# A change to a kernel

A Trainium2 kernel in Tile. Each change is traced through the code before it is run; then its result is given, and at the end why.

## The inputs

From the reference program:

~~~python
kernel_name = 'mk_recurrent_d2_jaxref_r8_415e50'
~~~

The reference program's inputs, by name, type and shape:

~~~text
L0_attn_x: float32 [8, 512, 128]
L0_attn_Wg: float32 [128, 128]
L0_attn_bg: float32 [128]
L0_attn_Wv: float32 [128, 128]
L0_attn_bv: float32 [128]
L0_attn_Wd: float32 [128, 128]
L0_attn_bd: float32 [128]
L0_ffn_macro_w: float32 [128, 4]
L0_ffn_micro_w: float32 [4, 128, 2]
L0_ffn_gate_w: float32 [8, 128, 256]
L0_ffn_up_w: float32 [8, 128, 256]
L0_ffn_down_w: float32 [8, 256, 128]
L1_attn_Wq: float32 [128, 128]
L1_attn_bq: float32 [128]
L1_attn_Wk: float32 [128, 128]
L1_attn_bk: float32 [128]
L1_attn_Wv: float32 [128, 128]
L1_attn_bv: float32 [128]
L1_attn_Wo: float32 [128, 128]
L1_attn_bo: float32 [128]
L1_ffn_gate_w: float32 [8, 128]
L1_ffn_w1: float32 [8, 128, 128]
L1_ffn_w2: float32 [8, 128, 128]
L1_ffn_w3: float32 [8, 128, 128]
L1_ffn_w1s: float32 [1, 128, 128]
L1_ffn_w2s: float32 [1, 128, 128]
L1_ffn_w3s: float32 [1, 128, 128]
~~~

## The kernel

This version passes the check below.

~~~python
from contextlib import ExitStack
import concourse.bass as bass
import concourse.tile as tile
from concourse import mybir
from concourse.masks import make_identity
from concourse._compat import with_exitstack
F32 = mybir.dt.float32
F32R = mybir.dt.float32r
F16 = mybir.dt.float16
I32 = mybir.dt.int32
AF = mybir.ActivationFunctionType
ALU = mybir.AluOpType
AX = mybir.AxisListType
PSUM = bass.MemoryType.PSUM
DRAM = bass.MemoryType.DRAM
P = 128
B = 8
S = 512
C = S // P
PARTS = ((0, 4), (4, 4))
ALL = 1000
PLAN = (
    ("pA", 4), ("const", 1), ("pA", ALL), ("pB", 4), ("wgu", 1), ("pB", ALL),
    ("f0A", ALL), ("rA", ALL), ("rB", ALL), ("late", ALL),
    ("mA", ALL), (("f0B", "sA"), (2, 3)), ("sA", ALL), ("f0B", ALL), ("mB", ALL), (("f1A", "sB"), (1, 2)),
    ("f1A", ALL), ("sB", ALL), ("f1B", ALL), ("aA", ALL), ("zA", ALL), ("aB", ALL), ("zB", ALL),
)
E0 = 4
E1 = 8
CLIPPED = "tile index compared with clipped cumulative counts, computed on chip"
@with_exitstack
def kernel_body(
    ctx: ExitStack,
    tc: tile.TileContext,
    x: bass.AP,
    wp0: bass.AP,
    wr0: bass.AP,
    wgu: bass.AP,
    wdn: bass.AP,
    wp1: bass.AP,
    wvo: bass.AP,
    wr1: bass.AP,
    w13: bass.AP,
    w2s: bass.AP,
    bcol: bass.AP,
    bo: bass.AP,
    out: bass.AP,
):
    nc = tc.nc
    cst = ctx.enter_context(tc.tile_pool(name="cst", bufs=1))
    per = ctx.enter_context(tc.tile_pool(name="per", bufs=1))
    wk = ctx.enter_context(tc.tile_pool(name="wk", bufs=2))
    sm = ctx.enter_context(tc.tile_pool(name="sm", bufs=1))
    dr = ctx.enter_context(tc.tile_pool(name="dr", bufs=1, space=DRAM))
    ps = ctx.enter_context(tc.tile_pool(name="ps", bufs=1, space=PSUM))
    BANKS = {"f": 4, "m": 2, "a": 2}
    def bank(kind, shape):
        return ps.tile(shape, F32, tag=kind, name="ps_" + kind, bufs=BANKS[kind])
    def ring(shape):
        return wk.tile(shape, F32, tag="ring", name="ring", bufs=9)
    XB = [per.tile([P, C, P], F32, name="x", tag=f"x{b}") for b in range(B)]
    def load_x(b):
        nc.sync.dma_start(out=XB[b], in_=x[b].rearrange("(c p) d -> p c d", p=P))
    def load(src, shape, name):
        t = cst.tile(shape, F32, name=name)
        nc.sync.dma_start(out=t, in_=src)
        return t
    def split(src, cols, name, eng, raw_tile, chunk=512):
        hi = cst.tile([P, cols], F32R, name=name + "h", tag=name + "h")
        lo = cst.tile([P, cols], F32R, name=name + "l", tag=name + "l")
        raws = []
        for c0 in range(0, cols, chunk):
            c1 = min(cols, c0 + chunk)
            raw = raw_tile([P, chunk])
            nc.sync.dma_start(out=raw[:, 0 : c1 - c0], in_=src[:, c0:c1])
            raws.append((c0, c1, raw))
        def parts():
            for c0, c1, raw in raws:
                nc.scalar.copy(hi[:, c0:c1], raw[:, 0 : c1 - c0])
                eng.tensor_tensor(
                    lo[:, c0:c1], raw[:, 0 : c1 - c0], hi[:, c0:c1], ALU.subtract
                )
        return hi, lo, parts
    x1d = dr.tile([B, P, C, P], F32, name="x1d")
    load_x(0)
    load_x(1)
    WR0 = cst.tile([P, P], F32, name="WR0")
    nc.scalar.dma_start(out=WR0, in_=wr0)
    BC = cst.tile([P, 6], F32, name="BC")
    nc.scalar.dma_start(out=BC, in_=bcol)
    load_x(2)
    load_x(3)
    WP0h, WP0l, wp0_parts = split(wp0, 3 * P, "WP0", nc.vector, ring)
    for b in range(4, B):
        load_x(b)
    WGUh, WGUl, wgu_parts = split(wgu, E0 * 1024, "WGU", nc.gpsimd, ring)
    WDN = load(wdn, [P, 2 * E1 * P], "WDN")
    ident = cst.tile([P, P], F32, name="ident")
    make_identity(nc, ident)
    mhalf = cst.tile([P, 16], F32, name="mhalf")
    nc.gpsimd.memset(mhalf, -0.5)
    ii = cst.tile([P, 40], I32, name="ii")
    nc.gpsimd.iota(ii, pattern=[[1, 40]], base=0, channel_multiplier=0)
    lowt = ring([P, P])
    nc.gpsimd.memset(lowt, 1.0)
    nc.gpsimd.affine_select(
        out=lowt, in_=lowt, compare_op=ALU.is_gt, fill=0.0, base=0,
        pattern=[[1, P]], channel_multiplier=-1,
    )
    zero = cst.tile([P, P + 3], F32, name="zero")
    nc.vector.memset(zero, 0.0)
    ones16 = cst.tile([P, P], F16, name="ones16")
    nc.vector.memset(ones16, 1.0)
    ones = cst.tile([P, 8], F32, name="ones")
    nc.vector.memset(ones, 1.0)
    smask = {}
    for E in (E0, E1):
        m = cst.tile([P, E, 16], F32, name=f"smask{E}")
        nc.vector.memset(m, 1.0)
        nc.vector.memset(m[:, :, 0:1], 0.0)
        smask[E] = m
    iof = cst.tile([P, 40], F32, name="iof")
    sli = cst.tile([P, 48], I32, name="sli")
    nc.gpsimd.iota(sli, pattern=[[P, 48]], base=0, channel_multiplier=1)
    slot = cst.tile([P, 48], F32, name="slot")
    ltri = cst.tile([P, P], F16, name="ltri")
    caus = cst.tile([P, P], F32, name="caus")
    pref = cst.tile([P, 8], F32, name="pref")
    hb = cst.tile([P, 2], F32, name="hb")
    def constants():
        nc.vector.tensor_copy(iof, ii)
        nc.vector.tensor_copy(slot, sli)
        nc.vector.tensor_copy(ltri, lowt)
        nc.vector.tensor_tensor(caus, lowt, ident, ALU.add)
        nc.vector.tensor_scalar(pref, iof[:, 0:8], -1.0, 8.0, ALU.mult, ALU.add)
        nc.vector.tensor_scalar(hb, BC[:, 0:2], 0.5, None, ALU.mult)
        wp0_parts()
    def layernorm(src, rows, nt):
        st = sm.tile([P, nt, 6], F32, tag="st", name="st", bufs=4)
        mv = sm.tile([P, nt, 2], F32, tag="mv", name="mv", bufs=4)
        for i in range(nt):
            nc.vector.bn_stats(out=st[:, i, :], in_=src[:, i, :])
        for i in range(nt):
            nc.vector.bn_aggr(out=mv[:, i, :], in_=st[:, i, :])
        ve = sm.tile([P, nt], F32, tag="ve", name="ve", bufs=4)
        nc.vector.tensor_scalar(ve, mv[:, :, 1], 1e-5, None, ALU.add)
        rs = sm.tile([P, nt], F32, tag="rs", name="rs", bufs=4)
        nc.gpsimd.tensor_tensor(rs, ve, mhalf[:, 0:nt], ALU.pow)
        nm = sm.tile([P, nt], F32, tag="nm", name="nm", bufs=4)
        nc.vector.scalar_tensor_tensor(nm, mv[:, :, 0], -1.0, rs, ALU.mult, ALU.mult)
        for i in range(nt):
            nc.scalar.activation(
                rows[:, i, 0:P], src[:, i, :], AF.Identity, bias=nm[:, i : i + 1],
                scale=rs[:, i : i + 1],
            )
    def transposed(rows, fu, kind):
        tp = bank(kind, [P, S])
        for i in range(C):
            nc.tensor.transpose(tp[:, i * P : (i + 1) * P], rows[:, i, 0:P], ident)
        nc.scalar.copy(fu, tp)
        return tp
    def halves(fu):
        hi = wk.tile([P, S], F32R, tag="xh", name="xh", bufs=2)
        lo = wk.tile([P, S], F32R, tag="xl", name="xl", bufs=2)
        nc.scalar.copy(hi, fu)
        nc.vector.tensor_tensor(lo, fu, hi, ALU.subtract)
        return hi, lo
    def gath(shape=(P, C, P)):
        return wk.tile(list(shape), F32, tag="gath", name="gath", bufs=5)
    def mm3(ps, lh, ll, rh, rl):
        nc.tensor.matmul(ps, lh, rh, start=True, stop=False)
        nc.tensor.matmul(ps, lh, rl, start=False, stop=False)
        nc.tensor.matmul(ps, ll, rh, start=False, stop=True)
    def first_max(sc, nt, E, pfx):
        mx = sm.tile([P, nt], F32, tag=pfx + "mx", name="mx")
        nc.vector.tensor_reduce(mx, sc, AX.X, ALU.max)
        eq = sm.tile([P, nt, E], F32, tag="fm" "eq", name="eq")
        nc.vector.tensor_tensor(
            eq, sc, mx[:, :, None].to_broadcast([P, nt, E]), ALU.is_equal
        )
        nc.vector.tensor_tensor(
            eq, eq, pref[:, None, 0:E].to_broadcast([P, nt, E]), ALU.mult
        )
        km = sm.tile([P, nt], F32, tag="fm" "km", name="km")
        nc.vector.tensor_reduce(km, eq, AX.X, ALU.max)
        oh = sm.tile([P, nt, E], F16, tag=pfx + "oh", name="oh")
        nc.vector.tensor_tensor(
            oh, eq, km[:, :, None].to_broadcast([P, nt, E]), ALU.is_equal
        )
        return mx, oh
    def routing(nt, E, ohk, NT, stride, pfx, kind):
        K = len(ohk)
        if K == 1:
            ohs = ohk[0]
        else:
            ohs = sm.tile([P, nt, E], F16, tag="os", name="os")
            nc.vector.tensor_tensor(ohs, ohk[0], ohk[1], ALU.add)
        rp = bank(kind, [P, 2, nt * E])
        flat = ohs.rearrange("p t e -> p (t e)")
        nc.tensor.matmul(rp[:, 1, :], ones16, flat, start=True, stop=True)
        nc.tensor.matmul(rp[:, 0, :], ltri, flat, start=True, stop=True)
        cnt = sm.tile([P, E, nt], F32, tag="cn", name="cn")
        nc.vector.tensor_copy(cnt, rp[:, 1, :].rearrange("p (t e) -> p e t", e=E))
        inc = sm.tile([P, E, nt], F32, tag="in", name="in")
        msk = smask[E] if nt == 16 else None
        nc.vector.tensor_tensor_scan(
            inc.rearrange("p e t -> p (e t)"), msk.rearrange("p e t -> p (e t)"),
            cnt.rearrange("p e t -> p (e t)"), 0.0, ALU.mult, ALU.add,
        )
        ni = sm.tile([P, E], I32, tag="ni", name="ni")
        nc.vector.tensor_scalar(ni, inc[:, :, nt - 1], 127.0, None, ALU.add)
        tl = sm.tile([P, E], I32, tag="tl", name="tl")
        nc.vector.tensor_single_scalar(tl, ni, 7, ALU.arith_shift_right)
        tlf = sm.tile([P, E], F32, tag="tf", name="tf")
        nc.vector.tensor_copy(tlf, tl)
        cs = sm.tile([P, E], F32, tag="cs", name="cs")
        nc.vector.tensor_tensor_scan(cs, ones[:, 0:E], tlf, 0.0, ALU.mult, ALU.add)
        ge = sm.tile([1, NT, E - 1], F32, tag="ge", name="ge")
        nc.vector.tensor_tensor(
            ge, iof[0:1, 0:NT, None].to_broadcast([1, NT, E - 1]),
            cs[0:1, None, 0 : E - 1].to_broadcast([1, NT, E - 1]), ALU.is_ge,
        )
        gs = sm.tile([1, NT], F32, tag="gs", name="gs")
        nc.vector.tensor_reduce(gs, ge, AX.X, ALU.add)
        eo = sm.tile([1, NT], I32, tag=pfx + "eo", name="eo", bufs=2)
        nc.vector.tensor_scalar(eo, gs, float(stride), None, ALU.mult)
        bs = sm.tile([P, E], F32, tag="bs", name="bs")
        nc.vector.tensor_tensor(bs, cs, tlf, ALU.subtract)
        ex = sm.tile([P, E, nt], F32, tag="ex", name="ex")
        nc.vector.tensor_tensor(ex, inc, cnt, ALU.subtract)
        nc.vector.scalar_tensor_tensor(
            ex, bs[:, :, None].to_broadcast([P, E, nt]), 128.0, ex, ALU.mult, ALU.add
        )
        pm = sm.tile([P, nt, E], F32, tag="pm", name="pm")
        nc.vector.tensor_tensor(
            pm, rp[:, 0, :].rearrange("p (t e) -> p t e", e=E),
            ex.rearrange("p e t -> p t e"), ALU.add,
        )
        pf = sm.tile([P, K, nt], F32, tag="pf", name="pf")
        for k in range(K):
            pk = sm.tile([P, nt, E], F32, tag="pk", name="pk")
            nc.vector.tensor_tensor(pk, pm, ohk[k], ALU.mult)
            nc.vector.tensor_reduce(pf[:, k, :], pk, AX.X, ALU.add)
        pi = sm.tile([P, K, nt], I32, tag=pfx + "pi", name="pi", bufs=2)
        nc.vector.tensor_copy(pi, pf)
        hm = sm.tile([P, K, nt], F32, tag=pfx + "hm", name="hm")
        last = nc.vector.scalar_tensor_tensor(
            hm, slot[:, None, 0 : K * nt].rearrange("p o (k t) -> p (o k) t", k=K),
            float(-K * nt * P), pf, ALU.add, ALU.subtract,
        )
        return pi, eo, hm, last.ins
    def fetch(dst, src, row0):
        nc.sync.dma_start(
            out=dst, in_=src[row0 : row0 + S, :].rearrange("(c p) d -> p c d", p=P)
        )
    def sorted_rows(name, NT, width):
        return dr.tile([NT * P, width], F32, name=name)
    def clear(d, width, i0, i1):
        nc.sync.dma_start(
            out=d[i0 * P : i1 * P, :].rearrange("(t p) d -> p t d", p=P),
            in_=zero[:, None, 0:width].to_broadcast([P, i1 - i0, width]),
        )
    def scatter(dst, col, src, group):
        r = nc.gpsimd.indirect_dma_start(
            out=dst, out_offset=bass.IndirectOffsetOnAxis(ap=col, axis=0), in_=src,
            in_offset=None,
        )
        tc.add_to_no_dep_group(group, r.ins)
        tc.declare_no_dep(r.ins, group=group, reason="each row of the table goes to a slot of its own")
    def pipeline(n, stages):
        depth = max(sk for _, sk in stages)
        held = {}
        for step in range(n + depth):
            for fn, sk in stages:
                j = step - sk
                if 0 <= j < n:
                    fn(j, held.setdefault(j, {}))
            held.pop(step - depth, None)
            yield
    def reg_offsets(eo, j, n, hi):
        _, vs = nc.values_load_multi_w_load_instructions(
            eo[0:1, j : j + n], [mybir.EngineType.PE], min_val=0, max_val=hi,
            skip_runtime_bounds_check_because=CLIPPED,
        )
        return vs
    ST = []
    for p_, (b0, nb) in enumerate(PARTS):
        nt = nb * C
        ST.append({
            "dx0": sorted_rows(f"dx0_{p_}", nt + E0 - 1, P + 3),
            "dx1": sorted_rows(f"dx1_{p_}", 2 * nt + E1 - 1, P + 2),
        })
    def pre0(pi_):
        b0, nb = PARTS[pi_]
        nt = nb * C
        s = ST[pi_]
        rows = []
        W01 = sm.tile([P, nt, 2], F32, tag="W01", name="W01")
        er = sm.tile([P, nt, 12], F32, tag="er", name="er")
        if pi_ == 1:
            rows_b = per.tile([P, nb, C, P + 3], F32, tag="V", name="rows_b")
        s["T"] = []
        for b in range(nb):
            if pi_ == 0:
                rb = per.tile([P, C, P + 3], F32, name="rows", tag="rows", bufs=4)
            else:
                rb = rows_b[:, b, :, :]
            rows.append(rb)
            layernorm(XB[b0 + b], rb, C)
            yield
        for b in range(nb):
            bt = slice(b * C, (b + 1) * C)
            fu = per.tile([P, S], F32, name="fu0", tag=f"h{b0 + b}")
            transposed(rows[b], fu, "f")
            s["T"].append(fu)
            rp = bank("f", [P, C, P])
            for i in range(C):
                nc.tensor.matmul(
                    rp[:, i, :], fu[:, i * P : (i + 1) * P], WR0, start=True, stop=True
                )
            nc.scalar.activation(er[:, bt, :], rp[:, :, 0:12], AF.Exp, scale=-1.0)
            yield
        nc.vector.tensor_scalar(er, er, 1.0, None, ALU.add)
        sg = sm.tile([P, nt, E0], F32, tag="sg", name="sg")
        nc.vector.reciprocal(sg, er[:, :, 0:E0])
        mx, oh = first_max(sg, nt, E0, "a")
        NT = nt + E0 - 1
        s["NT0"] = NT
        us = sm.tile([P, nt, 2, E0], F32, tag="us", name="us")
        nc.vector.tensor_tensor(
            us, er[:, :, E0:12].rearrange("p t (g j) -> p t j g", j=2),
            oh[:, :, None, :].to_broadcast([P, nt, 2, E0]), ALU.mult,
        )
        u = sm.tile([P, nt, 2], F32, tag="u", name="u")
        nc.vector.tensor_reduce(u, us, AX.X, ALU.add)
        nc.vector.reciprocal(u, u)
        s["r0"] = routing(nt, E0, [oh], NT, 1024, "a", "f")
        v = sm.tile([P, nt], F32, tag="v", name="v")
        nc.vector.tensor_scalar(v, mx, 1e-9, None, ALU.add)
        nc.vector.reciprocal(v, v)
        nc.vector.tensor_tensor(v, v, mx, ALU.mult)
        d = sm.tile([P, nt], F32, tag="d", name="d")
        nc.vector.tensor_reduce(d, u, AX.X, ALU.add)
        nc.vector.tensor_scalar(d, d, 1e-9, None, ALU.add)
        nc.vector.reciprocal(d, d)
        nc.vector.tensor_tensor(d, d, v, ALU.mult)
        nc.vector.tensor_tensor(
            W01, u, d[:, :, None].to_broadcast([P, nt, 2]), ALU.mult
        )
        posi = s["r0"][0]
        for b in range(nb):
            bt = slice(b * C, (b + 1) * C)
            nc.vector.tensor_copy(rows[b][:, :, P : P + 2], W01[:, bt, :])
            nc.vector.tensor_copy(rows[b][:, :, P + 2], s["r0"][2][:, 0, bt])
        for t in range(nt):
            scatter(s["dx0"], posi[:, 0, t : t + 1], rows[t // C][:, t % C, :], f"s0{pi_}")
            yield
    def recur(pi_):
        b0, nb = PARTS[pi_]
        s = ST[pi_]
        s["s"] = []
        kind = "a"
        for b in range(nb):
            hi, lo = halves(s["T"][b])
            pj = []
            for j in range(3):
                ps = bank(kind, [P, S])
                mm3(ps, WP0h[:, j * P : (j + 1) * P], WP0l[:, j * P : (j + 1) * P], hi, lo)
                t = ring([P, S])
                if j == 2:
                    nc.scalar.activation(t, ps, AF.Tanh, bias=BC[:, 2:3])
                else:
                    nc.scalar.activation(t, ps, AF.Tanh, bias=hb[:, j : j + 1], scale=0.5)
                pj.append(t)
            td, tg, tv = pj
            nc.vector.tensor_scalar(td, td, 0.499, 0.5, ALU.mult, ALU.add)
            nc.vector.scalar_tensor_tensor(tg, tg, 1.0, tv, ALU.add, ALU.mult)
            h = ring([P, S])
            nc.vector.tensor_tensor_scan(h, td, tg, 0.0, ALU.mult, ALU.add)
            sp = bank(kind, [P, C, P])
            for i in range(C):
                nc.tensor.transpose(sp[:, i, :], h[:, i * P : (i + 1) * P], ident)
            st = per.tile([P, C, P], F32, name="st", tag=f"h{b0 + b}")
            nc.scalar.activation(st, sp, AF.Copy, scale=0.5)
            s["s"].append(st)
            yield
    def ffn0(pi_):
        s = ST[pi_]
        NT = s["NT0"]
        eo = s["r0"][1]
        home = PARTS[pi_][1] * S
        dy = dr.tile([home + NT * P, P], F32, name=f"dy0_{pi_}")
        s["dy0"] = dy
        offs = {}
        def load(j, t):
            if j % 8 == 0:
                vs = reg_offsets(eo, j, min(8, NT - j), 1024 * (E0 - 1))
                for i, v in enumerate(vs):
                    offs[j + i] = v
            t["x"] = wk.tile([P, P + 3], F32, tag="xg", name="xg", bufs=6)
            ld = nc.sync.dma_start(out=t["x"], in_=s["dx0"][j * P : (j + 1) * P, :])
            if pi_ == 0:
                with tc.issue_after(ld.ins):
                    next(lates, None)
        def xpose(j, t):
            tp = bank("f", [P, P])
            nc.tensor.transpose(tp, t["x"][:, 0:P], ident)
            t["hi"] = wk.tile([P, P], F32R, tag="gh", name="gh", bufs=3)
            t["lo"] = wk.tile([P, P], F32R, tag="gl", name="gl", bufs=3)
            nc.scalar.copy(t["hi"], tp)
            nc.vector.tensor_tensor(t["lo"], tp, t["hi"], ALU.subtract)
        def gateup(j, t):
            v = offs[j]
            g = bank("f", [P, 512])
            u = bank("f", [P, 512])
            for ps, off in ((g, 0), (u, 512)):
                wh = WGUh[:, bass.ds(v + off, 512)]
                wl = WGUl[:, bass.ds(v + off, 512)]
                nc.tensor.matmul(ps, t["hi"], wh, start=True, stop=False)
                nc.tensor.matmul(ps, t["hi"], wl, start=False, stop=False)
                nc.tensor.matmul(ps, t["lo"], wh, start=False, stop=True)
            h = wk.tile([P, 512], F32, tag="sl", name="sl", bufs=3)
            nc.scalar.activation(h, g, AF.Silu)
            for e in range(2):
                c = slice(e * 256, (e + 1) * 256)
                nc.vector.scalar_tensor_tensor(
                    h[:, c], u[:, c], t["x"][:, P + e : P + e + 1], h[:, c],
                    ALU.mult, ALU.mult,
                )
            t["h"] = h
        def hpose(j, t):
            hp = bank("f", [P, 4, P])
            for i in range(4):
                nc.tensor.transpose(hp[:, i, :], t["h"][:, i * P : (i + 1) * P], ident)
            t["hT"] = wk.tile([P, 4, P], F32, tag="hT", name="hT")
            nc.scalar.copy(t["hT"][:, 0:2, :], hp[:, 0:2, :])
            nc.vector.tensor_copy(t["hT"][:, 2:4, :], hp[:, 2:4, :])
        def down(j, t):
            yp = bank("f", [P, P])
            vd = offs[j] // 2
            for i in range(4):
                nc.tensor.matmul(
                    yp, t["hT"][:, i, :], WDN[:, bass.ds(vd + i * P, P)],
                    start=(i == 0), stop=(i == 3),
                )
            y = wk.tile([P, P], F32, tag="y0", name="y0", bufs=12)
            nc.scalar.copy(y, yp)
            di = sm.tile([P, 1], I32, tag="di", name="di", bufs=4)
            nc.vector.scalar_tensor_tensor(
                di, slot[:, j : j + 1], float(home), t["x"][:, P + 2 : P + 3], ALU.add, ALU.add
            )
            scatter(dy, di, y, f"o0{pi_}")
        yield from pipeline(NT, [(load, 0), (hpose, 4), (xpose, 2), (gateup, 3), (down, 4)])
    def mid(pi_):
        b0, nb = PARTS[pi_]
        nt = nb * C
        s = ST[pi_]
        rows = []
        W01 = sm.tile([P, nt, 2], F32, tag="W01", name="W01")
        LG = sm.tile([P, nt, E1 + 1], F32, tag="LG", name="LG")
        if pi_ == 0:
            fus = per.tile([P, nb, S], F32, tag="fu", name="fu")
            Vs = per.tile([P, nb, C, P + 2], F32, tag="V", name="V")
        else:
            fus = cst.tile([P, nb, S], F32, tag="WGUh", name="fu")
            Vs = cst.tile([P, nb, C, 129], F32, tag="WGUl", name="V")
        s["fu"] = [fus[:, b, :] for b in range(nb)]
        s["V"] = [Vs[:, b, :, 0:129] for b in range(nb)]
        def norm(b):
            xb = XB[b0 + b]
            yg = gath()
            fetch(yg, s["dy0"], b * S)
            nc.scalar.activation(yg, yg, AF.Silu)
            nc.vector.tensor_tensor(yg, s["s"][b], yg, ALU.mult)
            nc.vector.tensor_tensor(xb, xb, yg, ALU.add)
            nc.sync.dma_start(out=x1d[b0 + b], in_=xb)
            rb = per.tile([P, C, P + 2], F32, name="rows", tag="rows", bufs=4)
            rows.append(rb)
            layernorm(xb, rb, C)
        def values(b):
            fu = s["fu"][b]
            V = s["V"][b]
            lp = transposed(rows[b], fu, "m")
            vp = bank("m", [P, C, P])
            for c in range(C):
                x_ = fu[:, c * P : (c + 1) * P]
                nc.tensor.matmul(
                    lp[:, c * E1 : (c + 1) * E1], x_, late["WVR"][:, P : P + E1],
                    start=True, stop=True,
                )
                nc.tensor.matmul(vp[:, c, :], x_, late["WVR"][:, 0:P], start=True, stop=True)
            nc.scalar.copy(
                LG[:, b * C : (b + 1) * C, 0:E1],
                lp[:, 0 : C * E1].rearrange("p (c e) -> p c e", e=E1),
            )
            nc.vector.tensor_tensor(
                V[:, :, 0:P], vp, late["bva"][:, None, :].to_broadcast([P, C, P]), ALU.add
            )
            nc.gpsimd.memset(V[:, :, P : P + 1], 1.0)
        for b in range(nb + 1):
            if b < nb:
                norm(b)
                yield
            if b > 0:
                values(b - 1)
                yield
        m0, oh0 = first_max(LG[:, :, 0:E1], nt, E1, "b")
        L2 = sm.tile([P, nt, E1], F32, tag="L2", name="L2")
        nc.vector.scalar_tensor_tensor(L2, oh0, -3e38, LG[:, :, 0:E1], ALU.mult, ALU.add)
        m1, oh1 = first_max(L2, nt, E1, "c")
        NT = 2 * nt + E1 - 1
        s["NT1"] = NT
        s["r1"] = routing(nt, E1, [oh0, oh1], NT, 384, "b", "m")
        nc.vector.tensor_copy(LG[:, :, E1], m1)
        nc.vector.tensor_tensor(
            LG, LG, m0[:, :, None].to_broadcast([P, nt, E1 + 1]), ALU.subtract
        )
        nc.scalar.activation(LG, LG, AF.Exp)
        m = sm.tile([P, nt], F32, tag="lm", name="lm")
        nc.vector.tensor_reduce(m, LG[:, :, 0:E1], AX.X, ALU.add)
        nc.vector.reciprocal(W01[:, :, 0], m)
        nc.vector.tensor_tensor(W01[:, :, 1], LG[:, :, E1], W01[:, :, 0], ALU.mult)
        s["mid"] = rows, W01
        yield
    def send1(pi_):
        b0, nb = PARTS[pi_]
        s = ST[pi_]
        rows, W01 = s["mid"]
        posi1 = s["r1"][0]
        for b in range(nb):
            bt = slice(b * C, (b + 1) * C)
            r2 = wk.tile([P, C, P + 2], F32, tag="r2", name="r2", bufs=3)
            nc.vector.tensor_copy(r2[:, :, 0:P], rows[b][:, :, 0:P])
            for k, r in enumerate((rows[b], r2)):
                nc.vector.tensor_copy(r[:, :, P], W01[:, bt, k])
                nc.vector.tensor_copy(r[:, :, P + 1], s["r1"][2][:, k, bt])
            for k, r in enumerate((rows[b], r2)):
                for i in range(C):
                    t = b * C + i
                    scatter(s["dx1"], posi1[:, k, t : t + 1], r[:, i, :], f"s1{pi_}")
                    yield
    def attn(pi_):
        b0, nb = PARTS[pi_]
        s = ST[pi_]
        s["at"] = [None] * nb
        s["sh"] = [None] * nb
        def feats(b, t):
            with tc.issue_after(s["r1"][3]):
                t["hi"], t["lo"] = halves(s["fu"][b])
            qk = []
            for j in range(2):
                ps = bank("a", [P, S])
                w = slice(j * P, (j + 1) * P)
                mm3(ps, late["WP1h"][:, w], late["WP1l"][:, w], t["hi"], t["lo"])
                e = ring([P, S])
                nc.scalar.activation(e, ps, AF.Exp, bias=BC[:, 3 + j : 4 + j])
                r = ring([P, S])
                nc.scalar.activation(r, ps, AF.Relu, bias=BC[:, 3 + j : 4 + j])
                nc.vector.scalar_tensor_tensor(r, e, 1.0, r, ALU.min, ALU.add)
                qk.append(r)
            t["q"], t["k"] = qk
        def shared(b, t):
            gp = bank("a", [P, S])
            mm3(gp, late["WP1h"][:, 2 * P : 3 * P], late["WP1l"][:, 2 * P : 3 * P], t["hi"], t["lo"])
            up = bank("a", [P, S])
            mm3(up, late["WP1h"][:, 3 * P : 4 * P], late["WP1l"][:, 3 * P : 4 * P], t["hi"], t["lo"])
            hs = wk.tile([P, S], F32, tag="hs", name="hs", bufs=1)
            nc.scalar.activation(hs, gp, AF.Silu)
            nc.vector.tensor_tensor(hs, up, hs, ALU.mult)
            t["hs"] = hs
        def shared_down(b, t):
            fp = bank("a", [P, C, P])
            for i in range(C):
                nc.tensor.matmul(
                    fp[:, i, :], t["hs"][:, i * P : (i + 1) * P], late["W2S"], start=True, stop=True
                )
            sh = per.tile([P, C, P], F32, name="sh", tag=f"x{b0 + b}")
            nc.scalar.copy(sh, fp)
            s["sh"][b] = sh
        def scores(b, t):
            kp = bank("a", [P, C - 1, P])
            for i in range(C - 1):
                nc.tensor.transpose(kp[:, i, :], t["k"][:, i * P : (i + 1) * P], ident)
            t["kn"] = ring([P, C - 1, P])
            nc.scalar.copy(t["kn"], kp)
            ap_ = bank("a", [P, C, P])
            for i in range(C):
                c = slice(i * P, (i + 1) * P)
                nc.tensor.matmul(ap_[:, i, :], t["k"][:, c], t["q"][:, c], start=True, stop=True)
            t["A"] = ring([P, C, P])
            nc.vector.tensor_tensor(
                t["A"], ap_, caus[:, None, :].to_broadcast([P, C, P]), ALU.mult
            )
        def states(b, t):
            V = s["V"][b]
            kp = bank("a", [P, C - 1, 129])
            t["kv"] = []
            for c in range(C - 1):
                nc.tensor.matmul(kp[:, c, :], t["kn"][:, c, :], V[:, c, :], start=True, stop=True)
            for c in range(C - 1):
                kv = wk.tile([P, 129], F32, tag="kv", name="kv", bufs=4)
                if c == 0:
                    nc.scalar.copy(kv, kp[:, c, :])
                else:
                    nc.vector.tensor_tensor(kv, kp[:, c, :], t["kv"][-1], ALU.add)
                t["kv"].append(kv)
        def outs(b, t):
            V = s["V"][b]
            at = per.tile([P, C, P], F32, name="at", tag=f"h{b0 + b}")
            for i2 in range(C // 2):
                op_ = bank("a", [P, 2, 129])
                for i in range(2):
                    c = 2 * i2 + i
                    nc.tensor.matmul(
                        op_[:, i, :], t["A"][:, c, :], V[:, c, :], start=True, stop=(c == 0)
                    )
                    if c > 0:
                        nc.tensor.matmul(
                            op_[:, i, :], t["q"][:, c * P : (c + 1) * P], t["kv"][c - 1],
                            start=False, stop=True,
                        )
                rd = sm.tile([P, 2], F32, tag="rd", name="rd", bufs=2)
                nc.vector.tensor_scalar(rd, op_[:, :, 128], 1e-6, None, ALU.add)
                nc.vector.reciprocal(rd, rd)
                for i in range(2):
                    nc.vector.scalar_tensor_tensor(
                        at[:, 2 * i2 + i, :], op_[:, i, 0:P], rd[:, i : i + 1], late["BO"],
                        ALU.mult, ALU.add,
                    )
            s["at"][b] = at
        yield from pipeline(
            nb,
            [(scores, 1), (feats, 0), (states, 1), (shared, 0), (outs, 1), (shared_down, 0)],
        )
    def ffn1(pi_):
        s = ST[pi_]
        NT = s["NT1"]
        eo = s["r1"][1]
        home = 2 * PARTS[pi_][1] * S
        dy = dr.tile([home + NT * P, P], F32, name=f"dy1_{pi_}")
        s["dy1"] = dy
        offs = {}
        W = lambda q: min(2, NT - 2 * q)
        def load(q, t):
            j = 2 * q
            if j % 8 == 0:
                vs = reg_offsets(eo, j, min(8, NT - j), 384 * (E1 - 1))
                for i, v in enumerate(vs):
                    offs[j + i] = v
            n = W(q)
            t["x"] = wk.tile([P, 2, P + 2], F32, tag="xg", name="xg", bufs=6)
            nc.sync.dma_start(
                out=t["x"][:, 0:n, :],
                in_=s["dx1"][j * P : (j + n) * P, :].rearrange("(i p) d -> p i d", p=P),
            )
        def xpose(q, t):
            n = W(q)
            tp = bank("f", [P, 2, P])
            for i in range(n):
                nc.tensor.transpose(tp[:, i, :], t["x"][:, i, 0:P], ident)
            t["xT"] = wk.tile([P, 2, P], F32, tag="xt1", name="xt1", bufs=2)
            nc.scalar.copy(t["xT"][:, 0:n, :], tp[:, 0:n, :])
        def gateup(q, t):
            n = W(q)
            gu = bank("f", [P, 2, 256])
            for i in range(n):
                nc.tensor.matmul(
                    gu[:, i, :], t["xT"][:, i, :], late["W13"][:, bass.ds(offs[2 * q + i], 256)],
                    start=True, stop=True,
                )
            h = wk.tile([P, 2, P], F32, tag="sl", name="sl", bufs=3)
            for i in range(n):
                sc = t["x"][:, i, P : P + 1]
                nc.scalar.activation(h[:, i, :], gu[:, i, 0:P], AF.Silu, scale=sc)
                nc.vector.scalar_tensor_tensor(
                    h[:, i, :], gu[:, i, P:256], sc, h[:, i, :], ALU.mult, ALU.mult
                )
            t["h"] = h
        def hpose(q, t):
            n = W(q)
            hp = bank("f", [P, 2, P])
            for i in range(n):
                nc.tensor.transpose(hp[:, i, :], t["h"][:, i, :], ident)
            t["hT"] = wk.tile([P, 2, P], F32, tag="hT", name="hT")
            nc.vector.tensor_copy(t["hT"][:, 0:n, :], hp[:, 0:n, :])
        def down(q, t):
            n = W(q)
            j = 2 * q
            yp = bank("f", [P, 2, P])
            for i in range(n):
                nc.tensor.matmul(
                    yp[:, i, :], t["hT"][:, i, :], late["W13"][:, bass.ds(offs[j + i] + 256, P)],
                    start=True, stop=True,
                )
            di = sm.tile([P, 2], I32, tag="di", name="di", bufs=4)
            nc.vector.scalar_tensor_tensor(
                di[:, 0:n], slot[:, j : j + n], float(home), t["x"][:, 0:n, P + 1], ALU.add, ALU.add
            )
            for i in range(n):
                y = wk.tile([P, P], F32, tag="y0", name="y0", bufs=12)
                nc.scalar.copy(y, yp[:, i, :])
                scatter(dy, di[:, i : i + 1], y, f"o1{pi_}")
        yield from pipeline((NT + 1) // 2, [(load, 0), (hpose, 5), (xpose, 2), (gateup, 3), (down, 5)])
    def fin(pi_):
        b0, nb = PARTS[pi_]
        s = ST[pi_]
        for b in range(nb):
            xb = gath()
            nc.sync.dma_start(out=xb, in_=x1d[b0 + b])
            ya = gath()
            yb = gath()
            fetch(ya, s["dy1"], b * S)
            fetch(yb, s["dy1"], (nb + b) * S)
            nc.vector.tensor_tensor(ya, ya, yb, ALU.add)
            nc.vector.tensor_tensor(ya, ya, s["sh"][b], ALU.add)
            nc.scalar.activation(ya, ya, AF.Silu)
            nc.vector.tensor_tensor(ya, ya, s["at"][b], ALU.mult)
            nc.vector.tensor_tensor(ya, ya, xb, ALU.add)
            nc.sync.dma_start(out=out[b0 + b].rearrange("(c p) d -> p c d", p=P), in_=ya)
            yield
    late = {}
    def late_loads():
        WVO = gath([P, 2 * P])
        nc.sync.dma_start(out=WVO, in_=wvo)
        WVR = cst.tile([P, P + E1], F32, name="WVR")
        bva = cst.tile([P, P], F32, name="bva")
        nc.sync.dma_start(out=WVR[:, P : P + E1], in_=wr1)
        late["WP1h"], late["WP1l"], parts = split(wp1, 4 * P, "WP1", nc.vector, gath)
        yield
        for p_ in range(len(PARTS)):
            NT = 2 * PARTS[p_][1] * C + E1 - 1
            for i0 in range(0, NT, 8):
                clear(ST[p_]["dx1"], P + 2, i0, min(NT, i0 + 8))
                yield
                if p_ == 0 and i0 == 8:
                    vop = bank("m", [P, P])
                    nc.tensor.matmul(vop, WVO[:, 0:P], WVO[:, P : 2 * P], start=True, stop=True)
                    nc.vector.tensor_copy(WVR[:, 0:P], vop)
                    bvb = gath([P, P])
                    nc.vector.tensor_copy(bvb, BC[:, 5:6].to_broadcast([P, P]))
                    vbp = bank("m", [P, P])
                    nc.tensor.matmul(vbp, bvb, WVO[:, P : 2 * P], start=True, stop=True)
                    nc.vector.tensor_copy(bva, vbp)
                    late.update(WVR=WVR, bva=bva)
                    parts()
        late["W13"] = load(w13, [P, E1 * 384], "W13")
        yield
        late["W2S"] = load(w2s, [P, P], "W2S")
        BO = cst.tile([P, P], F32, name="BO")
        nc.sync.dma_start(out=BO, in_=bo.partition_broadcast(P))
        late["BO"] = BO
    lates = late_loads()
    def run(g, n=1000):
        for _ in range(n):
            try:
                next(g)
            except StopIteration:
                return False
        return True
    def merge(*gs):
        live = [[g, n] for g, n in gs]
        while live:
            live = [e for e in live if run(*e)]
    for p_, (b0, nb) in enumerate(PARTS):
        clear(ST[p_]["dx0"], P + 3, 0, nb * C + E0 - 1)
    streams = {
        "pA": pre0(0), "pB": pre0(1), "rA": recur(0), "rB": recur(1), "f0A": ffn0(0),
        "f0B": ffn0(1), "mA": mid(0), "mB": mid(1), "aA": attn(0), "aB": attn(1),
        "f1A": ffn1(0), "f1B": ffn1(1), "zA": fin(0), "zB": fin(1), "late": lates,
        "sA": send1(0), "sB": send1(1),
    }
    def once(f):
        f()
        yield
    streams["const"] = once(constants)
    streams["wgu"] = once(wgu_parts)
    for name, n in PLAN:
        if isinstance(name, tuple):
            merge(*((streams[x], k) for x, k in zip(name, n)))
        else:
            run(streams[name], n)
_OUTS = [((B, S, P), "float32")]
def _layout(i):
    import numpy as np
    f = lambda n: np.asarray(i[n])
    a = {}
    a["x"] = f("L0_attn_x")
    a["wp0"] = np.concatenate([f("L0_attn_Wd").T, f("L0_attn_Wg").T, f("L0_attn_Wv").T], 1)
    wr = np.zeros((P, P), a["x"].dtype)
    wr[:, 0:E0] = f("L0_ffn_macro_w")
    wr[:, E0:12] = f("L0_ffn_micro_w").transpose(1, 0, 2).reshape(P, 8)
    a["wr0"] = wr
    g = f("L0_ffn_gate_w").reshape(E0, 2, P, 256)
    u = f("L0_ffn_up_w").reshape(E0, 2, P, 256)
    a["wgu"] = np.stack([g, u], 1).transpose(3, 0, 1, 2, 4).reshape(P, E0 * 1024)
    a["wdn"] = f("L0_ffn_down_w").reshape(E1, 2, P, P).transpose(2, 0, 1, 3).reshape(P, 2 * E1 * P)
    a["wp1"] = np.concatenate(
        [f("L1_attn_Wq").T, f("L1_attn_Wk").T, f("L1_ffn_w1s")[0], f("L1_ffn_w3s")[0]], 1
    )
    a["wvo"] = np.concatenate([f("L1_attn_Wv"), f("L1_attn_Wo").T], 1)
    a["wr1"] = f("L1_ffn_gate_w").T
    a["w13"] = (
        np.concatenate([f("L1_ffn_w1"), f("L1_ffn_w3"), f("L1_ffn_w2")], 2)
        .transpose(1, 0, 2).reshape(P, E1 * 384)
    )
    a["w2s"] = f("L1_ffn_w2s")[0]
    a["bcol"] = np.stack(
        [f("L0_attn_bd"), f("L0_attn_bg"), f("L0_attn_bv"), f("L1_attn_bq"), f("L1_attn_bk"),
         f("L1_attn_bv")], 1
    )
    a["bo"] = f("L1_attn_bo")
    return a
_ORDER = ["x", "wp0", "wr0", "wgu", "wdn", "wp1", "wvo", "wr1", "w13", "w2s", "bcol", "bo"]
def kernel(**inputs):
    import numpy as _np
    import concourse.bacc as _bacc
    import concourse.tile as _tile
    from concourse import mybir as _mybir
    from concourse.bass_utils import run_bass_kernel_spmd as _run
    laid = _layout(inputs)
    nc = _bacc.Bacc("TRN2", target_bir_lowering=False, num_devices=1)
    arrays, args = {}, []
    for name in _ORDER:
        a = _np.ascontiguousarray(laid[name])
        arrays[f"in_{name}_dram"] = a
        args.append(nc.dram_tensor(f"in_{name}_dram", a.shape, _mybir.dt.from_np(a.dtype), kind="ExternalInput").ap())
    for i, (shape, dtype) in enumerate(_OUTS):
        dt = _mybir.dt.from_np(_np.dtype(dtype))
        args.append(nc.dram_tensor(f"out_{i}_dram", shape, dt, kind="ExternalOutput").ap())
    with _tile.TileContext(nc, schedule_with_timeline_sim=True) as tc:
        kernel_body(tc, *args)
    r = _run(nc, [arrays], core_ids=[0])
    got = tuple(r.results[0][f"out_{i}_dram"] for i in range(len(_OUTS)))
    return got[0]
~~~

## The check

Each version is built for the chip and then run in the instruction-level simulator with its race detector on. The run must end, and the outputs must be finite and agree with the reference within bounds. A version can fail by a data race, a semaphore race, a deadlock, NaN or inf, wrong values, a read of memory that it has not written, or a refusal by the build. The simulator fills memory that was never written with NaN and refuses most reads of bytes that still belong to an earlier tile. Tile gives a tile its slot at its first write; tiles of one tag take their slots in the order in which the code first writes them, while other ready work may be reordered; a deadlock over slots is found when the kernel is built.

## Change 1, to the kernel above

~~~diff
--- before.py
+++ after.py
@@ -20,9 +20,9 @@
 PARTS = ((0, 4), (4, 4))
 ALL = 1000
 PLAN = (
-    ("pA", 4), ("const", 1), ("pA", ALL), ("pB", 4), ("wgu", 1), ("pB", ALL),
+    ("pA", 4), ("const", 1), ("pA", ALL), ("pB", ALL), ("wp0", 1), ("wgu", 1),
     ("f0A", ALL), ("rA", ALL), ("rB", ALL), ("late", ALL),
-    ("mA", ALL), (("f0B", "sA"), (2, 3)), ("sA", ALL), ("f0B", ALL), ("mB", ALL), (("f1A", "sB"), (1, 2)),
+    ("mA", ALL), ("f0B", ALL), ("mB", ALL), ("sA", ALL), (("f1A", "sB"), (1, 2)),
     ("f1A", ALL), ("sB", ALL), ("f1B", ALL), ("aA", ALL), ("zA", ALL), ("aB", ALL), ("zB", ALL),
 )
 E0 = 4
@@ -58,6 +58,8 @@
         return ps.tile(shape, F32, tag=kind, name="ps_" + kind, bufs=BANKS[kind])
     def ring(shape):
         return wk.tile(shape, F32, tag="ring", name="ring", bufs=9)
+    def gath(shape=(P, C, P)):
+        return wk.tile(list(shape), F32, tag="gath", name="gath", bufs=5)
     XB = [per.tile([P, C, P], F32, name="x", tag=f"x{b}") for b in range(B)]
     def load_x(b):
         nc.sync.dma_start(out=XB[b], in_=x[b].rearrange("(c p) d -> p c d", p=P))
@@ -93,7 +95,11 @@
     WP0h, WP0l, wp0_parts = split(wp0, 3 * P, "WP0", nc.vector, ring)
     for b in range(4, B):
         load_x(b)
-    WGUh, WGUl, wgu_parts = split(wgu, E0 * 1024, "WGU", nc.gpsimd, ring)
+    early = per.tile([P, 4, 512], F32, tag="fu", name="early")
+    spare = [early[:, c, :] for c in range(4)]
+    WGUh, WGUl, wgu_parts = split(
+        wgu, E0 * 1024, "WGU", nc.gpsimd, lambda sh: spare.pop() if spare else gath(sh)
+    )
     WDN = load(wdn, [P, 2 * E1 * P], "WDN")
     ident = cst.tile([P, P], F32, name="ident")
     make_identity(nc, ident)
@@ -134,7 +140,6 @@
         nc.vector.tensor_tensor(caus, lowt, ident, ALU.add)
         nc.vector.tensor_scalar(pref, iof[:, 0:8], -1.0, 8.0, ALU.mult, ALU.add)
         nc.vector.tensor_scalar(hb, BC[:, 0:2], 0.5, None, ALU.mult)
-        wp0_parts()
     def layernorm(src, rows, nt):
         st = sm.tile([P, nt, 6], F32, tag="st", name="st", bufs=4)
         mv = sm.tile([P, nt, 2], F32, tag="mv", name="mv", bufs=4)
@@ -165,8 +170,6 @@
         nc.scalar.copy(hi, fu)
         nc.vector.tensor_tensor(lo, fu, hi, ALU.subtract)
         return hi, lo
-    def gath(shape=(P, C, P)):
-        return wk.tile(list(shape), F32, tag="gath", name="gath", bufs=5)
     def mm3(ps, lh, ll, rh, rl):
         nc.tensor.matmul(ps, lh, rh, start=True, stop=False)
         nc.tensor.matmul(ps, lh, rl, start=False, stop=False)
@@ -773,6 +776,7 @@
         f()
         yield
     streams["const"] = once(constants)
+    streams["wp0"] = once(wp0_parts)
     streams["wgu"] = once(wgu_parts)
     for name, n in PLAN:
         if isinstance(name, tuple):
~~~

### Trace

1. The diff, in order.
   - PLAN: `("wgu", 1)` moves behind all of pB. A new stream `("wp0", 1)` sits just before it. sA, which was merged with f0B, now follows mB. Touched: tags rows, W01, bhm, bpi, r2, ring.
   - `gath` is defined earlier with the same tag, shape and `bufs=5`.
   - The WGU raws leave ring for `early` (per, tag "fu", [P,4,512]) and then gath.
   - `wp0_parts()` leaves `constants`; `streams["wp0"]` is added.

2. Raw chunks of WGU: E0*1024 = 4096 columns at chunk 512 gives 8 trips.
   - Trips 0 to 3 pop `early[:, 3, :]` down to `early[:, 0, :]`. `spare` is then empty and false, so trips 4 to 7 call `gath([P, 512])`.
   - Each raw is filled by `nc.sync.dma_start(out=raw[:, 0 : c1 - c0], ...)`, all 512 columns, before `parts()` reads it. The four early slices are disjoint, and c0/c1 travel with the raw, so reversed popping mixes nothing. Bytes and pairing hold.

3. Space: `early` is 4*512*4 = 8192 bytes per partition. The later `fus = per.tile([P, nb, S], F32, tag="fu")` is also 4*512*4 = 8192. A gath tile is 2048 bytes in either shape. No tag grows.

4. Can the shared slots be stuck?
   - "fu" has one slot. `early` is last read in `wgu_parts`, traced before f0A; `fus` of mid(0) is first written in mA. The readers of `early` need only WGUh/WGUl, whose slots are fresh.
   - gath: four raws, then WVO takes the fifth slot. The wp1 raw is sixth and needs the first gath raw released. Late work starts inside f0A, after wgu in the trace, and `wgu_parts` waits on nothing from late. No cycle.

5. Ring: formerly the WP0 raw plus 8 WGU raws filled nine slots, and `lowt` was a tenth tile, freed only by parts traced after the reads of lowt. Now only the WP0 raw and lowt are held early, so pressure falls.
   - Are WP0h/WP0l written before use? `("wp0", 1)` precedes `("rA", ALL)`, and `mm3(ps, WP0h[...` in recur is the first reader. Constants such as pref are still made before `first_max` runs in pA, since pA's first four yields cover only the layernorms.

6. Operands: the WGU subtract stays on GpSimd with SBUF operands, which the Trainium skill permits (GpSimd is barred from PSUM only). Everything starts at partition 0.

7. The serious place is sA behind mB. mid(0) leaves four `rows` tiles, tag "rows", bufs=4, kept in `s["mid"]` and read by `rows[b][:, :, 0:P]` in send1(0). mid(1) asks for four more of that tag. Its first write is the ScalarE activation in `layernorm(xb, rb, C)`, so that write waits for sA, which is traced later. W01 (one slot) and bhm (one slot) have the same shape: mid(1)'s `reciprocal(W01[:, :, 0], m)` and its routing's `hm` wait for sA's copies.

8. Does anything in sA wait for mB, closing a cycle?
   - sA reads mid(0)'s rows, W01, pi and hm, all finished in mA; it writes extra columns of the same rows and scatters to dx1_0, cleared by late.
   - Its only new tile is `r2`, tag "r2", bufs=3, which mid does not use. Trips b=0,1,2 take three slots; b=3 waits for the release of b=0's r2 by its own scatters.
   - Edges therefore run only from sA to mB. Order is fixed for first writes within one tag, and rows, W01 and hm all go mid(0) then mid(1).

9. Could an engine be plugged before sA gets through? The blocked instruction is on ScalarE, while sA needs DVE copies and Pool scatters. Layernorm temporaries st, mv, ve, rs and nm have four buffers, and mid(1) uses four sets, with earlier ones released. yg needs four of five gath slots, and WVO, the wp1 raw and bvb are finished by then. mB's routing on DVE depends on the blocked rows and so is not ready. No plug is found.

10. Data order: f1A's `in_=s["dx1"][...]` is still traced after all sA scatters, with `("sA", ALL)` ahead of the merge. bpi and beo have two buffers, so mid(1)'s routing need not wait for the readers of mid(0)'s values. mB's tiles in WGUh/WGUl still follow f0B, their last reader. Values are unchanged.

11. Weighing: no fault is met in buffers, shapes or arithmetic. The riskiest access is mid(1)'s write to "rows" while sA still owes reads. It closes because send1 allocates only `tag="r2"` and takes everything else from mid(0). The residual risk is a slot deadlock at build if the scheduler would not bring sA forward. A pass is forecast.

Verdict before the run: it passes the check (chance of passing: 77 in 100).

### Result

The version passed the check.

## Why change 1 passed

A near version read memory that it had not written, or went out of bounds:

~~~text
RuntimeError: Attempt to read data for sbuf tensor pref_144 (id: 41) accessed memory that's uninitialized
~~~

From that version to this one:

~~~diff
--- before.py
+++ after.py
@@ -21,5 +21,5 @@
 ALL = 1000
 PLAN = (
-    ("pA", ALL), ("const", 1), ("pB", ALL), ("wgu", 1),
+    ("pA", 4), ("const", 1), ("pA", ALL), ("pB", ALL), ("wp0", 1), ("wgu", 1),
     ("f0A", ALL), ("rA", ALL), ("rB", ALL), ("late", ALL),
     ("mA", ALL), ("f0B", ALL), ("mB", ALL), ("sA", ALL), (("f1A", "sB"), (1, 2)),
@@ -141,5 +141,4 @@
         nc.vector.tensor_scalar(pref, iof[:, 0:8], -1.0, 8.0, ALU.mult, ALU.add)
         nc.vector.tensor_scalar(hb, BC[:, 0:2], 0.5, None, ALU.mult)
-        wp0_parts()
     def layernorm(src, rows, nt):
         st = sm.tile([P, nt, 6], F32, tag="st", name="st", bufs=4)
@@ -778,4 +777,5 @@
         yield
     streams["const"] = once(constants)
+    streams["wp0"] = once(wp0_parts)
     streams["wgu"] = once(wgu_parts)
     for name, n in PLAN:
~~~

The easiest place to break is the order of `constants()` against pA. Tile reads a tile as the code has written it so far, so a constant must be written in code before its first reader; the message shows the failure when it is not.

`first_max` reads `pref[:, None, 0:E]`, and `pref` is written only by the `tensor_scalar` in `constants()`. In pre0 that read follows the first two loops over `b`. The first loop yields once after each of nb = 4 layernorms, so `("pA", 4), ("const", 1), ("pA", ALL)` stops pA after the fourth layernorm, runs `constants()`, and only then reaches `first_max`.

The near version had `("pA", ALL), ("const", 1)`: all of pA, `first_max` included, came before the write, and the simulator reported `pref_144` uninitialized. `ltri`, `iof` and `slot`, read in `routing`, stood in the same place, though the message names only `pref_144`.

Moving `wp0_parts()` into its own stream leaves it ahead of `rA`, the first reader of `WP0h`.

The other risk, sA behind mB with four-slot `rows`, did not deadlock: send1 newly allocates only `tag="r2"`, so it could be placed ahead of mid(1)'s writes.

On a chip. No chip run of this version is shown, and a pass in the simulator leaves that open.

The trace in hindsight. Step 5 decided the case: pA's first four yields are the layernorms, so `pref` is written before `first_max`; it treated this briefly, yet it is the exact line whose loss broke the near version. Its closing step ranked the `rows` slots as riskiest instead. Steps 7 to 9 found only edges from sA to mB, but the placement of sA ahead of the blocked writes rested on an assumption about the scheduler. The pass settles that doubt for this build. Recounted: 8 WGU raws, 4 in `early` and 4 in gath; WVO is the fifth gath tile, the wp1 raw the sixth.

To carry over. When a stream that writes constants is moved in an order plan, count the yields of each generator before it and confirm that the first read of every constant, such as `pref` in `first_max`, still comes later in the code.
